# A change to a kernel

A Trainium2 kernel in raw Bass. Each change is traced through the code before it is run; then its result is given, and at the end why.

## The inputs

From the reference program:

~~~python
kernel_name = 'mk_gnn_ffn_d2_gnn_r8_33c9d3'
~~~

The reference program's inputs, by name, type and shape:

~~~text
x: float32 [6250, 256]
src: int32 [106250]
dst: int32 [106250]
L0_gnn_W1: float32 [256, 256]
L0_gnn_b1: float32 [256]
L0_gnn_W2: float32 [256, 256]
L0_gnn_b2: float32 [256]
L0_gnn_prelu_a: float32 []
L0_ffn_W_ih: float32 [1024, 256]
L0_ffn_W_hh: float32 [1024, 256]
L0_ffn_b_ih: float32 [1024]
L0_ffn_b_hh: float32 [1024]
L0_ffn_W_lin: float32 [2, 256]
L0_ffn_b_lin: float32 [2]
L0_ffn_fw_att: float32 [1, 256]
L0_ffn_bw_att: float32 [1, 256]
L1_gnn_W: float32 [8, 256, 32]
L1_gnn_a: float32 [8, 64]
L1_ffn_router_w1: float32 [256, 128]
L1_ffn_router_b1: float32 [128]
L1_ffn_router_w2: float32 [128, 6]
L1_ffn_router_b2: float32 [6]
L1_ffn_expert_w1: float32 [6, 256, 256]
L1_ffn_expert_b1: float32 [6, 256]
L1_ffn_expert_w2: float32 [6, 256, 256]
L1_ffn_expert_b2: float32 [6, 256]
L1_ffn_expert_w3: float32 [6, 256, 256]
L1_ffn_expert_b3: float32 [6, 256]
~~~

## The kernel

This version passes the check below. Parts that the changes do not touch are left out, as marked.

~~~python
from contextlib import ExitStack
import concourse.bass as bass
from concourse import mybir
F32 = mybir.dt.float32
I32 = mybir.dt.int32
ALU = mybir.AluOpType
ACT = mybir.ActivationFunctionType
AX = mybir.AxisListType
P = 128
N = 6250
D = 256
NB = 49
NP_ = NB * P
BG = 7
# ... lines 15 to 19 left out
NIT = 52
NT = NIT * TIT
# ... lines 22 to 24 left out
C = 125
# ... lines 26 to 28 left out
NEXP = 6
# ... lines 30 to 33 left out
STEPS = 56
NX = 4
# ... lines 36 to 39 left out
class Mem:
# ... lines 41 to 43 left out
    def sb(self, name, shape, dt=F32):
        return self.ctx.enter_context(self.nc.sbuf_tensor(name, shape, dt))
    def ps(self, name, shape, dt=F32):
        return self.ctx.enter_context(self.nc.psum_tensor(name, shape, dt))
    def sem(self, name):
        Mem.semaphores.append(self.nc.alloc_semaphore(name=name))
        return Mem.semaphores[-1]
# ... lines 51 to 56 left out
def stage_constants(nc, cst, io):
    with ExitStack() as ctx:
# ... lines 59 to 70 left out
        half = NT // 2
# ... lines 72 to 79 left out
        def _(pool):
            pool.iota(ii[:], [[1, P]], base=0, channel_multiplier=0).then_inc(iota_ok, 1)
            pool.iota(own_i[:], [[1, 1]], base=0, channel_multiplier=1).then_inc(iota_ok, 1)
# ... lines 83 to 91 left out
        def _(dve):
# ... lines 93 to 95 left out
            dve.tensor_copy(cst["iota"][:], ii[:]).then_inc(v, 1)
# ... lines 97 to 102 left out
            for h in range(2):
                dve.tensor_tensor(cst["rel"][:, 0, h * half:(h + 1) * half], dst_f[:, h * half:(h + 1) * half],
                                  ps[:, h, 0:half], ALU.subtract).then_inc(v, 1)
            dve.tensor_tensor(cst["rel"][:, 1, 0:NT].rearrange("p (g k) -> p g k", k=JT),
                              dst_f[:].rearrange("p (g k) -> p g k", k=JT),
                              ps[:, 2, 0:NJ].unsqueeze(2).to_broadcast([P, NJ, JT]), ALU.subtract).then_inc(v, 1)
            dve.tensor_tensor(span[:, 0:NJ - 1], heads[:, 1:NJ], heads[:, 0:NJ - 1], ALU.subtract).then_inc(v, 1)
# ... lines 110 to 112 left out
            dve.tensor_reduce(span[:, NJ:NJ + 1], span[:, 0:NJ], AX.X, ALU.max).then_inc(v, 1)
            dve.wait_ge(v, 12)
            dve.tensor_scalar(cst["wide"][:, 0:1], span[:, NJ:NJ + 1], float(P), None, ALU.is_ge).then_inc(v, 1)
            dve.tensor_scalar(cst["wide"][:, 1:2], span[:, NJ:NJ + 1], float(P), None, ALU.is_lt).then_inc(v, 1)
            dve.tensor_scalar(is_wide[:, 0:1], span[:, NJ:NJ + 1], float(P), None, ALU.is_ge).then_inc(v, 1)
            dve.tensor_scalar(is_wide[:, 1:2], span[:, NJ:NJ + 1], float(P), None, ALU.is_lt).then_inc(v, 1)
            dve.tensor_scalar(fixed[:], cst["iota"][0:1, 0:NJ], float(NB), float(P), ALU.min, ALU.mult).then_inc(v, 1)
# ... lines 120 to 124 left out
            dve.tensor_scalar(fixed[:], fixed[:], is_wide[:, 0:1], None, ALU.mult).then_inc(v, 1)
            dve.memset(cst["sel"][:, 0:1], 0.0).then_inc(v, 1)
            dve.tensor_tensor(apart[:, 1:NJ], first_f[:, 1:NJ], first_f[:, 0:NJ - 1], ALU.subtract).then_inc(v, 1)
            dve.wait_ge(v, 23)
            dve.scalar_tensor_tensor(out=fixed[:], in0=first_f[0:1, :], scalar=is_wide[:, 1:2], in1=fixed[:],
                                     op0=ALU.mult, op1=ALU.add).then_inc(v, 1)
            dve.tensor_scalar(cst["sel"][:, 1:NJ], apart[:, 1:NJ], own_p[:, 0:1], None, ALU.is_equal).then_inc(v, 1)
# ... lines 132 to 145 left out
def stage_row_pass(nc, cst, name, kind, table, to, degrees=None, w=None, bias=None, own=None, acc=None):
# ... lines 147 to 154 left out
    with ExitStack() as ctx:
# ... lines 156 to 173 left out
        if kind == "last":
            at_node = [m.sb(f"{name}_at_node{b}", [P, 2, D]) for b in range(2)]
            row = [m.sb(f"{name}_row{b}", [P, D]) for b in range(2)]
# ... lines 177 to 187 left out
        issue = m.sem(f"{name}_issue")
# ... lines 189 to 198 left out
        def _(sp):
# ... lines 200 to 205 left out
            def round_of(i, last):
                first = windows(mybir.EngineType.SP, RG * i, RG if last else RG + firsts_of)
                for u in range(RG):
# ... lines 209 to 217 left out
                    sp.dma_start(to[bass.ds(first[u], P), :], frm[:]).then_inc(stored, 16)
# ... lines 219 to 229 left out
        def _(pool):
            for t in range(NT):
                if t % G4 == 0:
                    pool.wait_ge(summed, t + G4)
                    pool.sem_inc(issue, 1)
# ... lines 235 to 238 left out
        def _(act):
# ... lines 240 to 248 left out
            with act.Fori(0, ROUNDS) as i:
                if kind == "last":
                    first = windows(mybir.EngineType.Activation, RG * i, RG)
                for u in range(RG):
# ... lines 253 to 257 left out
                    act.sem_inc(issue, 1)
# ... lines 259 to 262 left out
                    if turns:
# ... lines 264 to 268 left out
                        act.sem_inc(issue, 1)
# ... lines 270 to 272 left out
                    if kind == "mid":
                        act.wait_ge(made, g + 3)
                        act.wait_ge(stored, 16 * g + 16)
                        act.sem_inc(issue, 1)
# ... lines 277 to 280 left out
        def _(dve):
            dve.sem_inc(scaled, 2)
            def count_starts():
# ... lines 284 to 286 left out
                dve.tensor_scalar(none[:], deg[:], 0.0, float(EP), ALU.is_equal, ALU.mult).then_inc(deg_v, 1)
# ... lines 288 to 293 left out
                dve.tensor_tensor(upto[:], upto[:], total[:], ALU.subtract).then_inc(deg_v, 1)
# ... lines 295 to 298 left out
            def finish(g, b):
# ... lines 300 to 310 left out
                if kind == "edge":
                    dve.wait_ge(stored, per_store * g + per_store)
                    dve.tensor_scalar(x[b][:], raw[b][:, 0:D], inv[:, 0:1], None, ALU.mult).then_inc(scaled, 1)
# ... lines 314 to 348 left out
            def one_group(g, u):
                dve.tensor_tensor(onehot[:, u % OG], cst["iota"][:].unsqueeze(1).to_broadcast([P, JT, P]),
                                  cst["rel"][:, 1, bass.ds(JT * g, JT)].unsqueeze(2).to_broadcast([P, JT, P]),
                                  ALU.is_equal).then_inc(onehot_ready, 1)
# ... lines 353 to 372 left out
            def tiles_alone():
# ... lines 374 to 376 left out
                with dve.Fori(0, NT // 4) as i:
# ... lines 378 to 380 left out
                    for u in range(4):
                        t = 4 * i + u
                        dve.wait_ge(alone_added, t + 4)
                        dve.tensor_scalar(onehot[:, u, 0, :], cst["iota"][:], cst["rel"][:, 0, bass.ds(t, 1)], None,
                                          ALU.is_equal).then_inc(alone_ready, 1)
# ... lines 386 to 484 left out
def stage_over_sums(nc, cst, io, acc):
    with ExitStack() as ctx:
# ... lines 487 to 508 left out
        def _(dve):
# ... lines 510 to 512 left out
            for i in range(n):
                dve.wait_ge(made, i + 1)
                a = acc[:, 0:2, i * HC:(i + 1) * HC]
                dve.tensor_tensor(a, a, ps[i % 2][:, :, 0:HC], ALU.mult).then_inc(v, 1)
# ... lines 517 to 523 left out
def stage_nodes(nc, cst, name, make, steps, loads=(), norm=True, keep=None, keep_row=False, hT=None, proj=None,
                outs=(), rows_too=None):
    turns = proj is not None
    with ExitStack() as ctx:
# ... lines 528 to 530 left out
        row = [m.sb(f"{name}_row{u}", [P, BG, D]) for u in range(2)] if norm else pre
# ... lines 532 to 554 left out
        no = len(outs)
# ... lines 556 to 562 left out
        def _(sp):
# ... lines 564 to 573 left out
            def store_keep(g, u, n):
                if keep is not None:
                    sp.wait_ge(v, V0 + nv * g + (nv if keep_row else steps))
                    sp.dma_start(batch(keep, g), (row if keep_row else pre)[u][:]).then_inc(kept[u], 16)
                if rows_too is not None:
                    sp.wait_ge(v, V0 + nv * g + nv)
                    sp.dma_start(batch(rows_too, g), row[u][:]).then_inc(rows_kept[u], 16)
            if keep is not None or proj is not None:
                each_batch(sp, body)
            for u, count in ((0, NG - NG // 2), (1, NG // 2)):
                if keep is not None:
                    sp.wait_ge(kept[u], 16 * count + 16)
                if rows_too is not None:
                    sp.wait_ge(rows_kept[u], 16 * count + 16)
                if proj is not None:
                    sp.wait_ge(stored[u], 16 * no * count + 16)
# ... lines 590 to 635 left out
        def _(act):
# ... lines 637 to 643 left out
            def body(g, u, n):
                if hT is not None and not (isinstance(g, int) and g == NG - 1):
                    fix(g + 1, 1 - u)
                if norm:
                    act.wait_ge(v, V0 + nv * g + steps + 3)
# ... lines 649 to 664 left out
        def _(pe):
# ... lines 666 to 680 left out
            def body(g, u, n):
# ... lines 682 to 685 left out
                for b in range(BG + 1 if turns else 0):
                    if b < BG:
                        pe.wait_ge(turn_out, BG * g + (b if b >= 2 else 1))
                        for k in range(2):
                            ins = pe.transpose(psT[b % 2][:, k * P:(k + 1) * P], row[u][:, b, k * P:(k + 1) * P],
                                               cst["ident"][:])
                        ins.then_inc(turn, 1)
                    if b > 0 and proj is not None:
# ... lines 694 to 702 left out
def stage_load(nc, name, pairs):
    with ExitStack() as ctx:
# ... lines 705 to 707 left out
        def _(sp):
            for to, view in pairs:
                sp.dma_start(to if isinstance(to, bass.AP) else to[:], view).then_inc(done, 16)
# ... lines 711 to 743 left out
def stage_sweeps(nc, cst, mem, name, sweeps, skip=0, unless=None, blanks=None):
# ... lines 745 to 747 left out
    with ExitStack() as ctx:
# ... lines 749 to 766 left out
        if blanks is not None:
# ... lines 768 to 774 left out
        def only_if_needed(eng, program):
            if unless is None:
# ... lines 777 to 781 left out
        def _(pe):
            def from_inputs(step, u):
                for half in range(2):
                    for q, gate in enumerate(GATES):
                        col = gate * D + half * P
                        for kk in range(2):
                            pe.matmul(ps[u][half][:, q * C:(q + 1) * C], wih[:, kk, col:col + P],
                                      xs[:, kk, bass.ds(step, 1), :].rearrange("p a c -> p (a c)"),
                                      start=(q == 0 and kk == 0), stop=False, skip_group_check=True)
            def program():
                with pe.Fori(0, sweeps) as w:
                    with pe.Fori(0, LS // 2) as r:
                        for u in range(2):
                            from_inputs(2 * (r + R0) + u, u)
                            pe.wait_ge(h_ready[0], w * (LS + 1) + 2 * r + u + 1)
                            for half in range(2):
                                for q, gate in enumerate(GATES):
                                    col = gate * D + half * P
                                    pe.matmul(ps[u][half][:, q * C:(q + 1) * C], whh[:, 0, col:col + P], h[:, 0, :],
                                              start=False, stop=False, skip_group_check=True)
                            pe.wait_ge(h_ready[1], w * (LS + 1) + 2 * r + u + 1)
                            for half in range(2):
                                for q, gate in enumerate(GATES):
                                    col = gate * D + half * P
                                    ins = pe.matmul(ps[u][half][:, q * C:(q + 1) * C], whh[:, 1, col:col + P],
                                                    h[:, 1, :], start=False, stop=(q == 3), skip_group_check=True)
                                ins.then_inc(gates[half], 1)
# ... lines 809 to 812 left out
        def _(act):
            def program():
                with act.Fori(0, sweeps) as w:
                    with act.Fori(0, LS // 2) as r:
                        for u in range(2):
                            s = w * LS + 2 * r + u
                            for k in range(2):
                                act.wait_ge(gates[k], s + 1)
                                for q in (0, 1, 3, 2):
                                    to = qc[:, k, 0:C] if q == 3 else gs[:, k, q * C:(q + 1) * C]
                                    act.activation(to, ps[u][k][:, q * C:(q + 1) * C],
# ... lines 824 to 843 left out
        def _(dve):
            def program():
                with dve.Fori(0, sweeps) as w:
# ... lines 847 to 851 left out
                    with dve.Fori(0, LS // 2) as r:
                        for u in range(2):
                            s = w * LS + 2 * r + u
                            for k in range(2):
                                dve.wait_ge(acted[k], 4 * s + 3)
                                dve.tensor_tensor(pr[k][:], gs[:, k, 0:2 * C], qc[:, k, :], ALU.mult
# ... lines 858 to 861 left out
                            for k in range(2):
# ... lines 863 to 865 left out
                                dve.tensor_tensor(h[:, k, :], gs[:, k, 2 * C:3 * C], tc[k][:], ALU.mult
# ... lines 867 to 874 left out
                dve.tensor_tensor(dif[:], nxt[:], start[:], ALU.subtract).then_inc(loaded, 1)
                dve.wait_ge(loaded, 2 * sweeps + 1)
                dve.tensor_tensor(dif[:], dif[:], dif[:], ALU.mult).then_inc(judged, 1)
                dve.wait_ge(judged, 1)
                dve.tensor_reduce(far[:, 0:1], dif[:].rearrange("p k c -> p (k c)"), AX.X, ALU.max).then_inc(judged, 1)
                dve.wait_ge(far_turned, 1)
                dve.tensor_reduce(far[0:1, 1:2], ps_far[0:1, :], AX.X, ALU.max).then_inc(judged, 1)
# ... lines 882 to 885 left out
def stage_gated_sums(nc, cst, io, hist):
    TC = 500
    NC_ = 13
    with ExitStack() as ctx:
# ... lines 890 to 894 left out
        one = m.sb("one_row", [P, TC])
# ... lines 896 to 903 left out
        def _(sp):
            for to, frm in ((wl, io["W_lin"]), (bl, io["b_lin"].to_broadcast([P, 2])), (fw, io["fw"]), (bw, io["bw"])):
                sp.dma_start(to[:], frm).then_inc(w_in, 16)
# ... lines 907 to 918 left out
        def _(dve):
            dve.wait_ge(w_in, 64)
            for k in range(2):
                for l in range(2):
                    dve.tensor_copy(wlb[:, k, l, :], wl[:, k, l:l + 1].to_broadcast([P, P])).then_inc(spread, 1)
            dve.tensor_scalar(nbw[:], bw[:], -1.0, None, ALU.mult).then_inc(spread, 1)
            dve.memset(one[:], 1.0).then_inc(spread, 1)
            dve.wait_ge(spread, 6)
            for i, (a, b) in enumerate(cols):
# ... lines 928 to 934 left out
                dve.tensor_tensor(w[:, :, a:b], hist[:, :, a:b], gate[:, 0:n].unsqueeze(1).to_broadcast([P, 2, n]),
                                  ALU.mult).then_inc(v, 1)
                dve.wait_ge(v, 5 * i + 3)
                for k in range(2):
                    first = 0.0 if i == 0 else inc[:, k, a - 1:a]
                    dve.tensor_tensor_scan(inc[:, k, a:b], one[:, 0:n], w[:, k, a:b], first, ALU.mult, ALU.add
# ... lines 941 to 947 left out
            link(dve.tensor_tensor(w[:, :, 0:N], inc[:, :, 0:N], w[:, :, 0:N], ALU.subtract))
            for k in range(2):
                total = one[:, k:k + 1]
                link(dve.tensor_copy(total, inc[:, k, N - 1:N]))
                link(dve.tensor_scalar(inc[:, k, 0:N], inc[:, k, 0:N], total, nbw[:, k:k + 1], ALU.subtract, ALU.mult))
                link(dve.scalar_tensor_tensor(out=w[:, k, 0:N], in0=w[:, k, 0:N], scalar=fw[:, k:k + 1],
                                              in1=inc[:, k, 0:N], op0=ALU.mult, op1=ALU.add))
                link(dve.scalar_tensor_tensor(out=hist[:, k, 0:N], in0=hist[:, k, 0:N], scalar=2.0, in1=w[:, k, 0:N],
                                              op0=ALU.mult, op1=ALU.add))
CE = NIT * P
def stage_blank(nc, cst, blank, hist):
    with ExitStack() as ctx:
# ... lines 960 to 962 left out
        def _(dve):
# ... lines 964 to 966 left out
            for r in range(blank.shape[1]):
                dve.tensor_scalar(blank[:, r, D + 1:D + 2], cst["own_p"][:], float(NP_ + (r % 2) * P), None, ALU.add
# ... lines 969 to 997 left out
def stage_own_scores(nc, cst, io, s_seg, lines):
    R = 4
    with ExitStack() as ctx:
# ... lines 1001 to 1004 left out
        node = m.sb("ow_node", [P, CE + 2], I32)
        cut = [m.sb(f"ow_cut{c}", [P, CE]) for c in range(2)]
# ... lines 1007 to 1009 left out
        run, carry, init = m.sb("ow_run", [1, P]), m.sb("ow_carry", [1, P]), m.sb("ow_init", [P, 1])
# ... lines 1011 to 1015 left out
        issue, loaded, scattered = m.sem("ow_issue"), m.sem("ow_loaded"), m.sem("ow_scattered")
# ... lines 1017 to 1019 left out
        def _(sp):
            sp.dma_start(scores[:], s_seg.rearrange("(b p) h -> p b h", p=P)).then_inc(loaded, 16)
            for j in range(TIT):
                sp.dma_start(node[j * H8:(j + 1) * H8, :], io["dst_pieces"][j:j + 1, :].to_broadcast([H8, CE + 2])
# ... lines 1024 to 1034 left out
            to = lines[:, 0:3 * P].rearrange("(j i h) (c e) -> j c h i e", i=NIT, h=H8, c=3)
# ... lines 1036 to 1039 left out
            for c, (frm, step) in enumerate(((top, DONE), (cut[0], CUTS), (cut[1], CUTS))):
                sp.wait_ge(v, step)
                for j in range(TIT):
                    sp.dma_start(to[j, c], frm[j * H8:(j + 1) * H8, :].rearrange("h (i e) -> h i e", e=P)
# ... lines 1044 to 1067 left out
        def _(act):
            act.sem_inc(copied, R)
            with act.Fori(0, NIT // R) as r:
                for u in range(R):
                    act.wait_ge(turned, R * r + u + R + 1)
                    act.sem_inc(issue, 1)
                    act.activation(own[:, bass.ds((R * r + u) * P, P)], ps[u][:], ACT.Copy).then_inc(copied, 1)
        @block.vector
        def _(dve):
# ... lines 1077 to 1082 left out
            for c, k in ((0, 0), (1, 2)):
                link(dve.tensor_tensor(cut[c][:], node[:, 1:CE + 1], node[:, k:CE + k], ALU.not_equal))
                link(dve.tensor_scalar(cut[c][:], cut[c][:], -BIG, None, ALU.mult))
            for c in range(2):
                link(dve.tensor_reduce(least[:, :, c], cut[c][:].rearrange("p (i e) -> p i e", e=P), AX.X, ALU.min))
# ... lines 1088 to 1090 left out
            link(dve.tensor_reduce(ends[:, 1:2], cut[0][:], AX.X, ALU.min))
# ... lines 1092 to 1109 left out
def stage_attention(nc, cst, io, table, lines, acc):
# ... lines 1111 to 1113 left out
    with ExitStack() as ctx:
        m = Mem(nc, ctx)
        rows = m.sb("at_rows", [P, RB * TIT, W])
        ids = [m.sb(f"at_ids{i}", [P, TIT], I32) for i in range(2)]
# ... lines 1118 to 1120 left out
        line, run = m.sb("at_line", [1, 2, P]), m.sb("at_run", [1, P])
# ... lines 1122 to 1144 left out
        summed, added = m.sem("at_summed"), m.sem("at_added")
        forth_done = m.sem("at_forth_done")
        faded = m.sem("at_faded")
        issue = m.sem("at_issue")
# ... lines 1149 to 1176 left out
        def _(pool):
            with pool.Fori(0, NIT // RB) as r:
                for u in range(RB):
                    pool.wait_ge(ids_in[u % 2], 32 * r + 16 * (u // 2) + 16)
                    for t in range(TIT):
                        if t % G4 == 0:
                            pool.wait_ge(summed, AHEAD * r + TIT * u + t + G4)
                            pool.sem_inc(issue, 1)
# ... lines 1185 to 1188 left out
        def _(act):
            def prepare(n, u, step):
                if step == 5:
                    act.wait_ge(rows_in[u], 4 * TIT * (n - u) + 16 * TIT)
                    act.wait_ge(pe_turned, TURNS * n + 1)
                    act.sem_inc(issue, 1)
# ... lines 1195 to 1210 left out
            def group(n, u, left):
                act.wait_ge(ex_ready, n + 2)
                for t in range(TIT):
                    if t % G4 == 0:
                        act.wait_ge(summed, TIT * n + t + AHEAD - G4)
                        act.sem_inc(issue, 1)
                        at = t % (2 * G4)
                        act.activation(spread[:, at:at + G4], ex[u][:, t:t + G4, :].unsqueeze(3)
                                       .to_broadcast([P, G4, H8, P // H8]), ACT.Copy).then_inc(spread_ready, G4)
# ... lines 1220 to 1225 left out
        def _(dve):
            dve.memset(acc[:], 0.0).then_inc(added, 2)
# ... lines 1228 to 1232 left out
            def prepare(n, b, step):
# ... lines 1234 to 1243 left out
                if step == 7:
# ... lines 1245 to 1248 left out
                    link(dve.scalar_tensor_tensor(out=z[:], in0=z[:], scalar=0.2, in1=z[:], op0=ALU.mult, op1=ALU.max))
# ... lines 1250 to 1278 left out
                if step == 15:
# ... lines 1280 to 1284 left out
                    mark(dve.tensor_tensor(fade[:, 0:1], init[0:H8, 0:1], top[0:H8, 0:1], ALU.subtract))
                    link(dve.tensor_tensor(z[:], z[:], top[:], ALU.subtract))
                    mark(dve.tensor_scalar(fade[:, 0:1], fade[:, 0:1], 0.0, None, ALU.min))
                    assert at[0] == NV, at[0]
            def program(joint):
# ... lines 1290 to 1293 left out
                def weigh_and_place(n, u, t):
                    rv = rows[:, TIT * u + t:TIT * u + t + G4, 0:D].rearrange("p t (h d) -> p t h d", h=H8)
                    dve.tensor_tensor(rv, rv, ex[u][:, t:t + G4, :].unsqueeze(3).to_broadcast([P, G4, H8, D // H8]),
                                      ALU.mult).then_inc(weighted, G4)
# ... lines 1298 to 1300 left out
                    dve.tensor_tensor(onehot[:, at:at + G4, :], cst["iota"][:].unsqueeze(1).to_broadcast([P, G4, P]),
                                      rel[:, bass.ds(TIT * n + t, G4)].unsqueeze(2).to_broadcast([P, G4, P]),
                                      ALU.is_equal).then_inc(onehot_ready, G4)
                weigh_and_place(0, 0, 0)
                def group(n, u, left):
                    for t in range(TIT):
                        if t % G4 == 0 and t + G4 < TIT:
                            weigh_and_place(n, u, t + G4)
                        elif t % G4 == 0 and left:
                            dve.wait_ge(ex_ready, n + 3)
                            weigh_and_place(n + 1, (u + 1) % RB, 0)
                        if t % (4 * joint) == 0:
                            _, first = nc.values_load_multi_w_load_instructions(
                                cst["first"][0:1, int(joint > 1),
                                             bass.ds((TIT // joint) * n + t // joint, min(4, TIT // joint))],
                                engines=[mybir.EngineType.DVE], min_val=0, max_val=NP_ - 1)
                        if left == 2:
                            prepare(n + 2, u % 2, t)
                        if t == joint - 1:
                            dve.wait_ge(ex_ready, n + 2)
                            dve.wait_ge(added, (TIT // joint) * n + 2)
                            a = acc[:, :, bass.ds(first[0], 1)]
                            dve.tensor_tensor(a, a, factor[:, u, :].unsqueeze(2), ALU.mult).then_inc(faded, 1)
                        if t % joint == joint - 1:
                            g = t // joint
                            dve.wait_ge(summed, TIT * n + t + AHEAD + 1)
                            dve.wait_ge(added, (TIT // joint) * n + g + 2)
                            dve.wait_ge(faded, n + 1)
                            a = acc[:, :, bass.ds(first[g % 4], P)]
                            dve.tensor_tensor(a, a, part[g % 2][:, :, 0:P], ALU.add).then_inc(added, 1)
# ... lines 1331 to 1333 left out
        def _(pe):
# ... lines 1335 to 1358 left out
            def program(joint):
# ... lines 1360 to 1363 left out
                def group(n, u, left):
                    for t in range(TIT):
# ... lines 1366 to 1373 left out
                        if t % joint == 0:
                            pe.wait_ge(added, (TIT // joint) * n + g + 1)
# ... lines 1376 to 1388 left out
def stage_route(nc, cst, io, f_d, xs_d, plan, weights):
    with ExitStack() as ctx:
        m = Mem(nc, ctx)
        f = [[m.sb(f"ro_f{u}{k}", [P, BG, RW]) for k in range(2)] for u in range(2)]
        rw1, rb1, rw2, rb2 = m.sb("rw1", [P, 2, P]), m.sb("rb1", [P, 1]), m.sb("rw2", [P, NEXP]), m.sb("rb2", [1, NEXP])
        fT, rh = m.sb("ro_fT", [P, 2, BC]), m.sb("ro_rh", [P, BC])
        lg, pr, oh1, oh2, key, both, place = (m.sb(f"ro_{n}", [P, BG, NEXP])
                                              for n in ("lg", "pr", "oh1", "oh2", "key", "both", "place"))
        s = [m.sb(f"ro_s{i}", [P, BG, 1]) for i in range(8)]
        base, taken = m.sb("ro_base", [P, NEXP]), m.sb("ro_taken", [P, BG + 1, NEXP])
        token = m.sb("ro_token", [P, BG])
        pos_f = m.sb("ro_pos_f", [P, BG, 2])
        pos = [m.sb(f"ro_pos{u}", [P, BG, 2], I32) for u in range(2)]
# ... lines 1402 to 1407 stand in the diff
        w_in, experts_in = m.sem("ro_w_in"), m.sem("ro_experts_in")
        f_in = [m.sem(f"ro_f_in{u}") for u in range(2)]
        turned, copied = m.sem("ro_turned"), m.sem("ro_copied")
        mixed_in, bent = m.sem("ro_mixed_in"), m.sem("ro_bent")
        lgs, v, expd, picked, ranked = (m.sem(f"ro_{n}") for n in ("lgs", "v", "expd", "picked", "ranked"))
        placed, planned = m.sem("ro_placed"), m.sem("ro_planned")
        scattered = [m.sem(f"ro_scattered{u}") for u in range(2)]
        block = ctx.enter_context(nc.Block())
# ... lines 1416 to 1418 left out
        def _(sp):
            for to, frm in ((rw1, rows2(io["rw1"])), (rb1, io["rb1"]), (rw2, io["rw2"]), (rb2, io["rb2"])):
                sp.dma_start(to[:], frm).then_inc(w_in, 16)
            for g in range(NG):
# ... lines 1423 to 1426 left out
                if g == 1:
                    for to, frm in weights:
                        sp.dma_start(to, frm).then_inc(experts_in, 16)
            sp.wait_ge(experts_in, 16 * len(weights))
            for u, count in ((0, NG - NG // 2), (1, NG // 2)):
                sp.wait_ge(scattered[u], 32 * BG * count)
# ... lines 1433 to 1463 left out
        def _(pe):
            pe.wait_ge(w_in, 64)
            for g in range(NG):
# ... lines 1467 to 1487 left out
                for b in range(BG):
                    pe.matmul(psl[:, b * NEXP:(b + 1) * NEXP], rh[:, b * P:(b + 1) * P], rw2[:], start=True, stop=False)
                    ins = pe.matmul(psl[:, b * NEXP:(b + 1) * NEXP], cst["ones"][0:1, :], rb2[:], start=False, stop=True)
# ... lines 1491 to 1498 left out
        def _(dve):
            dve.tensor_scalar(base[:], cst["iota"][:, 0:NEXP], float(REG), None, ALU.mult).then_inc(v, 1)
            iota = cst["iota"][:, 0:NEXP].unsqueeze(1).to_broadcast([P, BG, NEXP])
            def wide(t):
                return t[:].to_broadcast([P, BG, NEXP])
            for g in range(NG):
# ... lines 1505 to 1512 left out
                def pick(first, val, oh):
                    link(dve.tensor_tensor(key[:], pr[:], wide(val), ALU.not_equal))
                    link(dve.tensor_scalar(key[:], key[:], 64.0, None, ALU.mult))
                    link(dve.tensor_tensor(key[:], key[:], iota, ALU.add))
                    link(dve.tensor_reduce(first[:], key[:], AX.X, ALU.min))
                    link(dve.tensor_tensor(oh[:], iota, wide(first), ALU.is_equal))
                dve.wait_ge(lgs, g + 1)
                link(dve.tensor_copy(lg[:], psl[:, 0:BG * NEXP].rearrange("p (b e) -> p b e", b=BG)))
                link(dve.tensor_reduce(s[0][:], lg[:], AX.X, ALU.max))
                link(dve.tensor_tensor(lg[:], lg[:], wide(s[0]), ALU.subtract))
                dve.wait_ge(expd, 2 * g + 1)
                link(dve.tensor_reduce(s[1][:], pr[:], AX.X, ALU.add))
                link(dve.reciprocal(s[1][:], s[1][:]))
                link(dve.tensor_tensor(pr[:], pr[:], wide(s[1]), ALU.mult))
                link(dve.tensor_reduce(s[2][:], pr[:], AX.X, ALU.max))
                pick(s[3], s[2], oh1)
                link(dve.scalar_tensor_tensor(out=pr[:], in0=oh1[:], scalar=-4.0, in1=pr[:], op0=ALU.mult,
                                              op1=ALU.add))
                link(dve.tensor_reduce(s[6][:], pr[:], AX.X, ALU.max))
                mark(dve.tensor_scalar(token[:], cst["iota"][:, g * BG:(g + 1) * BG], float(P), cst["own_p"][:, 0:1],
                                       ALU.mult, ALU.add))
                link(dve.tensor_tensor(s[4][:], s[6][:], s[2][:], ALU.subtract))
# ... lines 1535 to 1544 left out
                mark(dve.tensor_tensor(f[u][1][:, :, D:D + 1], s[5][:], s[0][:], ALU.mult))
                for k in range(2):
                    mark(dve.tensor_copy(f[u][k][:, :, D + 1:D + 2], token[:].unsqueeze(2)))
# ... lines 1548 to 1553 left out
                for k, oh in enumerate((oh1, oh2)):
                    link(dve.tensor_tensor(key[:], oh[:], place[:], ALU.mult))
                    link(dve.tensor_reduce(pos_f[:, :, k:k + 1], key[:], AX.X, ALU.add))
# ... lines 1557 to 1564 left out
            def step(ins):
                at[0] += 1
                ins.then_inc(planned, 1)
                dve.wait_ge(planned, at[0])
            S2 = STEPS + NX
            step(dve.tensor_tensor(upto[:], taken[0:1, BG, :], base[0:1, :], ALU.subtract))
            step(dve.tensor_tensor(more[:], upto[:].unsqueeze(2).to_broadcast([1, NEXP, REG // T2]),
                                   cst["by_tile"][0:1, 0:REG // T2].unsqueeze(1).to_broadcast([1, NEXP, REG // T2]),
                                   ALU.is_gt))
            step(dve.tensor_reduce(nt[:].unsqueeze(2), more[:], AX.X, ALU.add))
            step(dve.tensor_tensor_scan(upto[:], cst["ones"][0:1, 0:NEXP], nt[:], 0.0, ALU.mult, ALU.add))
            steps = cst["iota"][0:1, 0:S2]
            step(dve.tensor_tensor(past[:], steps.unsqueeze(2).to_broadcast([1, S2, NEXP]),
                                   upto[:].unsqueeze(1).to_broadcast([1, S2, NEXP]), ALU.is_ge))
# ... lines 1579 to 1584 stand in the diff
                                          op1=ALU.add))
            step(dve.tensor_scalar(row[:], row[:], float(NEXP * REG), None, ALU.min))
            step(dve.tensor_scalar(expert[:], expert[:], float(NEXP - 1), None, ALU.min))
            step(dve.tensor_copy(plan["row"][:], row[:]))
            step(dve.tensor_copy(plan["expert"][:], expert[:]))
def stage_experts(nc, cst, xs_d, plan, allw, out):
    with ExitStack() as ctx:
        m = Mem(nc, ctx)
        cur = [m.sb(f"ex_w{u}", [P, WT]) for u in range(2)]
        x = [m.sb(f"ex_x{u}", [P, 2, RW]) for u in range(NX)]
        gate = [m.sb(f"ex_gate{u}", [P, 2]) for u in range(2)]
        xT, h1, h2, y = ([m.sb(f"ex_{n}{u}", [P, 2, T2]) for u in range(2)] for n in ("xT", "h1_", "h2_", "y"))
        ids = [m.sb(f"ex_ids{u}", [P, 2], I32) for u in range(2)]
        psT = [m.ps(f"ex_psT{u}", [P, 2, T2]) for u in range(2)]
        ps1 = [m.ps(f"ex_ps1{u}", [P, 2, T2]) for u in range(2)]
        ps2 = [m.ps(f"ex_ps2{u}", [P, 2, T2]) for u in range(2)]
        psy = [m.ps(f"ex_psy{u}", [P, 2, D]) for u in range(2)]
        x_in = [m.sem(f"ex_x_in{u}") for u in range(NX)]
        turned, xT_ready = m.sem("ex_turned"), m.sem("ex_xT_ready")
        w12_ready, w3_ready = m.sem("ex_w12_ready"), m.sem("ex_w3_ready")
# ... lines 1605 to 1611 stand in the diff
                                                            min_val=0, max_val=top)[1]
        @block.sync
        def _(sp):
            def load(first, u):
                sp.dma_start(x[u][:], xs_d[bass.ds(first, T2), :].rearrange("(c p) w -> p c w", p=P)
                             ).then_inc(x_in[u], 16)
            first = load_plan("row", mybir.EngineType.SP, 0, NX, NEXP * REG)
            for u in range(NX):
                load(first[u], u)
            with sp.Fori(0, STEPS // NX) as i:
                first = load_plan("row", mybir.EngineType.SP, NX * i + NX, NX, NEXP * REG)
                for u in range(NX):
                    sp.wait_ge(gated, NX * i + u + 1)
                    sp.sem_inc(issue, 1)
                    sp.wait_ge(turned, NX * i + u + 1)
                    sp.sem_inc(issue, 1)
# ... lines 1628 to 1649 stand in the diff
            act.sem_inc(h1_ready, 4)
            act.sem_inc(h2_ready, 4)
            def take(s, u):
                act.wait_ge(turned, s + 1)
                act.wait_ge(l1, s + 1)
                act.sem_inc(issue, 1)
                act.activation(xT[u][:], psT[u][:], ACT.Copy).then_inc(xT_ready, 1)
            def bend(s, u, ps, to, made, ready, used, col):
                act.wait_ge(used, s + 1)
                act.wait_ge(made, s + 3)
                act.sem_inc(issue, 1)
                for half in range(2):
                    act.activation(to[u][:, half, :], ps[u][:, half, :], ACT.Relu,
                                   bias=cur[u][:, col + half:col + half + 1]).then_inc(ready, 1)
            take(0, 0)
            bend(0, 0, ps1, h1, l1, h1_ready, l3, B1)
            with act.Fori(0, STEPS // 2) as i:
# ... lines 1667 to 1672 left out
        def _(dve):
# ... lines 1674 to 1685 left out
            e = load_plan("expert", mybir.EngineType.DVE, 0, 2, NEXP - 1)
            copy12(0, 0, e[0])
            copy12(1, 1, e[1])
            copy3(0, 0, e[0])
            def steps_of(i):
                e = load_plan("expert", mybir.EngineType.DVE, NX * i + 1, NX + 1, NEXP - 1)
                for q in range(NX):
                    s, u = NX * i + q, q % 2
                    copy3(s + 1, 1 - u, e[q])
# ... lines 1695 to 1701 stand in the diff
                    dve.tensor_copy(gate[u][:], x[q][:, :, D:D + 1].rearrange("p c w -> p (c w)")
                                    ).then_inc(gated, 1)
                    dve.wait_ge(l3, s + 3)
                    dve.tensor_tensor(y[u][:], psy[u][:], cur[u][:, B3:B3 + D].unsqueeze(1).to_broadcast([P, 2, D]),
                                      ALU.add).then_inc(biased, 1)
                    dve.wait_ge(biased, s + 1)
                    dve.wait_ge(ids_ready, s + 1)
                    dve.wait_ge(gated, s + 1)
                    for c in range(2):
                        ins = dve.tensor_scalar(y[u][:, c, :], y[u][:, c, :], gate[u][:, c:c + 1], None, ALU.mult)
                    ins.then_inc(y_ready, 1)
            steps_of(0)
            with dve.Fori(1, STEPS // NX) as i:
                steps_of(i)
        @block.tensor
        def _(pe):
# ... lines 1718 to 1720 left out
            def turn(s, u, q, count):
                pe.wait_ge(x_in[q], count)
# ... lines 1723 to 1727 left out
            def layer(s, u, ps, at, src, ready_in, need, free, made):
                pe.wait_ge(ready_in, need)
                pe.wait_ge(free, 2 * s + 2)
                for half in range(2):
                    for k in range(2):
                        col = at + k * D + half * P
                        ins = pe.matmul(ps[u][:, half, :], cur[u][:, col:col + P], src[u][:, k, :], start=(k == 0),
# ... lines 1735 to 1741 left out
            with pe.Fori(0, STEPS // NX) as i:
                for q in range(NX):
                    s, u = NX * i + q, q % 2
                    turn(s + 1, 1 - u, (q + 1) % NX, 16 * i + 16 + 16 * ((q + 1) // NX))
# ... lines 1746 to 1755 left out
def build(nc, io, out):
# ... lines 1757 to 1759 left out
    with ExitStack() as ctx:
        m = Mem(nc, ctx)
        cst = {
            "ident": m.sb("ident", [P, P]), "before": m.sb("before", [P, P]), "iota": m.sb("iota", [P, P]), "ones": m.sb("ones", [P, P]),
            "rel": m.sb("rel", [P, 2, NT + 2]), "first": m.sb("first", [1, 2, NT], I32),
            "wide": m.sb("wide", [1, 2], I32),
            "sel": m.sb("sel", [P, NJ]), "window": m.sb("window", [1, NJ], I32), "ids": m.sb("ids", [P, NT], I32),
            "own_p": m.sb("own_p", [P, 1]), "by_tile": m.sb("by_tile", [1, REG // T2]),
            "slope": m.sb("slope", [P, 1]), "start": m.sb("run_start", [P, NB], I32), "runs": dram("runs", (EP, H8)),
        }
        cst["loads"] = [("slope", io["prelu_a"].to_broadcast([P, 1])), ("ids", io["srcT"])]
# ... lines 1771 to 1775 left out
        with ExitStack() as lctx:
            acc = Mem(nc, lctx).sb("acc", [P, 3, NP_ + P])
            hist = acc[:, 0:2, 0:NP_]
            with ExitStack() as gctx:
# ... lines 1780 to 1782 left out
                stage_load(nc, "gw", [(w1, rows2(io["W1T"])), (w2, rows2(io["W2T"])),
                                      (b1, io["b1"].to_broadcast([P, D])), (b2, io["b2"].to_broadcast([P, D])),
# ... lines 1785 to 1793 left out
            with ExitStack() as sctx:
                sm = Mem(nc, sctx)
                mem = {"wih": sm.sb("wih", [P, 2, 4 * D]), "whh": sm.sb("whh", [P, 2, 4 * D]),
# ... lines 1797 to 1799 left out
                       "start": sm.sb("start", [P, 4, C]), "settled": sm.sb("settled", [1, 1], I32), "hist": hist}
# ... lines 1801 to 1817 left out
                            outs=[(h_t, 0, D + H8), (s_seg, D + H8, D + 2 * H8)])
        with ExitStack() as ectx:
            em = Mem(nc, ectx)
            lines = dram("score_lines", (NT * H8, 3 * P + 2))
            stage_own_scores(nc, cst, io, s_seg, lines)
            acc = em.sb("acc_att", [P, 3, NP_ + P])
            stage_attention(nc, cst, io, h_t, lines, acc)
            stage_over_sums(nc, cst, io, acc)
            stage_nodes(nc, cst, "n5", make_x2, 1, loads=[x2_d], keep=out[0:NP_, :], hT=acc, rows_too=f_d)
# ... lines 1827 to 1833 stand in the diff
            weights += [(allw[:, e, B3:B3 + D], io["eb3"][:, e, :].to_broadcast([P, D])) for e in range(NEXP)]
            stage_route(nc, cst, io, f_d, xs_d, plan, weights)
            stage_experts(nc, cst, xs_d, plan, allw, out)
def layout(z):
    import numpy as np
    a = {k: np.asarray(v) for k, v in z.items()}
    src = np.concatenate([a["src"], np.zeros(EP - E, np.int32)]).reshape(NT, P)
    dst = np.concatenate([a["dst"], np.full(EP - E, NP_ - 1, np.int32)]).reshape(NT, P)
    tiles = lambda t: np.ascontiguousarray(t.reshape(NIT, TIT, P).transpose(0, 2, 1))
    row = lambda v: np.ascontiguousarray(v.reshape(1, -1))
# ... lines 1844 to 1849 left out
    halves = lambda w: np.ascontiguousarray(w.reshape(NEXP, 2, P, D).transpose(2, 0, 1, 3))
    cols2 = lambda b: np.ascontiguousarray(b.reshape(NEXP, 2, P).transpose(2, 0, 1))
    return {
# ... lines 1853 to 1860 left out
        "b_lin": row(a["L0_ffn_b_lin"]), "fw": half_cols(a["L0_ffn_fw_att"]), "bw": half_cols(a["L0_ffn_bw_att"]),
# ... lines 1862 to 1867 left out
        "rb1": a["L1_ffn_router_b1"].reshape(P, 1), "rw2": a["L1_ffn_router_w2"], "rb2": row(a["L1_ffn_router_b2"]),
# ... lines 1869 to 1871 left out
        "b1": row(a["L0_gnn_b1"]), "b2": row(a["L0_gnn_b2"]),
# ... lines 1873 to 1885 left out
~~~

## The check

Each version is built for the chip and then run in the instruction-level simulator with its race detector on. The run must end, and the outputs must be finite and agree with the reference within bounds. A version can fail by a data race, a semaphore race, a deadlock, NaN or inf, wrong values, a read of memory that it has not written, or a refusal by the build. The simulator fills memory that was never written with NaN and refuses most reads of bytes that still belong to an earlier tile. The race detector takes semaphore waits and drains, with what follows from them, as order. Queue order serves between TensorE's matmuls and transposes, except in the row-tile case below; on another engine it does not order a compute instruction's write after an earlier compute instruction's read, whatever the distance. It also counts as data races, when nothing orders them, two engines on one PSUM bank and 32-partition quadrant, reads included; two matmuls from different row tiles of one tiling mode into one bank and quadrant; and two Pool instructions in which different Q7 cores both read or both write the same 16 partitions, the cores being counted from each operand's start partition. A wait on an engine's compute instruction covers its earlier compute instructions. Most reads of SBUF or PSUM bytes last written under another tensor's name are refused, padding included.

## Change 1, to the kernel above

~~~diff
--- before.py
+++ after.py
@@ -1402,6 +1402,8 @@
         more, nt, upto = m.sb("ro_more", [1, NEXP, REG // T2]), m.sb("ro_nt", [1, NEXP]), m.sb("ro_upto", [1, NEXP])
         past, past_nt = m.sb("ro_past", [1, STEPS + NX, NEXP]), m.sb("ro_past_nt", [1, STEPS + NX, NEXP])
         expert, tile, row = (m.sb(f"ro_{n}", [1, STEPS + NX]) for n in ("expert", "tile", "row"))
+        odd, half = m.sb("ro_odd", [1, STEPS + NX]), m.sb("ro_half", [1, STEPS + NX])
+        twice, evens = m.sb("ro_twice", [1, (STEPS + NX) // 2]), m.sb("ro_evens", [1, STEPS + NX, (STEPS + NX) // 2])
         psT = [m.ps(f"ro_psT{i}", [P, 512]) for i in range(2)]
         psh = [m.ps(f"ro_psh{i}", [P, 512]) for i in range(2)]
         psl, psc = m.ps("ro_psl", [P, 512]), m.ps("ro_psc", [P, 2, BG * NEXP])
@@ -1579,6 +1581,14 @@
             step(dve.tensor_reduce(expert[:].unsqueeze(2), past[:], AX.X, ALU.add))
             step(dve.tensor_tensor(past_nt[:], past[:], nt[:].unsqueeze(1).to_broadcast([1, S2, NEXP]), ALU.mult))
             step(dve.tensor_reduce(tile[:].unsqueeze(2), past_nt[:], AX.X, ALU.add))
+            step(dve.tensor_scalar(twice[:], cst["iota"][0:1, 0:S2 // 2], 2.0, None, ALU.mult))
+            step(dve.tensor_tensor(evens[:], tile[:].unsqueeze(2).to_broadcast([1, S2, S2 // 2]),
+                                   twice[:].unsqueeze(1).to_broadcast([1, S2, S2 // 2]), ALU.is_gt))
+            step(dve.tensor_reduce(half[:].unsqueeze(2), evens[:], AX.X, ALU.add))
+            step(dve.tensor_tensor(odd[:], tile[:], half[:], ALU.subtract))
+            for to, count in (("even", half), ("odd", odd)):
+                step(dve.tensor_scalar(count[:], count[:], 32.0, 32.0, ALU.mult, ALU.max))
+                step(dve.tensor_copy(plan[to][:], count[:]))
             step(dve.tensor_tensor(tile[:], steps, tile[:], ALU.subtract))
             step(dve.tensor_scalar(row[:], expert[:], float(REG), None, ALU.mult))
             step(dve.scalar_tensor_tensor(out=row[:], in0=tile[:], scalar=float(T2), in1=row[:], op0=ALU.mult,
@@ -1605,7 +1615,7 @@
         l1, h1_ready, l2, h2_ready, l3 = (m.sem(f"ex_{n}") for n in ("l1", "h1_ready", "l2", "h2_ready", "l3"))
         ids_ready, gated = m.sem("ex_ids_ready"), m.sem("ex_gated")
         biased, y_ready = m.sem("ex_biased"), m.sem("ex_y_ready")
-        added, issue = m.sem("ex_added"), m.sem("ex_issue")
+        added, issue = [m.sem(f"ex_added{u}") for u in range(2)], m.sem("ex_issue")
         block = ctx.enter_context(nc.Block())
         def load_plan(name, eng_type, at, n, top):
             return nc.values_load_multi_w_load_instructions(plan[name][0:1, bass.ds(at, n)], engines=[eng_type],
@@ -1628,22 +1638,30 @@
                     load(first[u], u)
             for u in range(NX):
                 sp.wait_ge(x_in[u], 16 * (STEPS // NX + 1))
-            sp.wait_ge(added, 32 * STEPS)
+            for u in range(2):
+                sp.wait_ge(added[u], 16 * STEPS)
         @block.gpsimd
         def _(pool):
-            def add(s, u):
+            def add(s, u, even=None, odd=None):
                 pool.wait_ge(y_ready, s + 3)
-                if not (isinstance(s, int) and s == 0):
-                    pool.wait_ge(added, 32 * s)
                 pool.sem_inc(issue, 1)
+                if even is not None:
+                    pool.wait_ge(added[0], even)
+                    pool.sem_inc(issue, 1)
+                    pool.wait_ge(added[1], odd)
+                    pool.sem_inc(issue, 1)
+                elif u == 1:
+                    pool.wait_ge(added[0], 32)
                 for c in range(2):
                     pool.indirect_dma_start(out, bass.IndirectOffsetOnAxis(ids[u][:, c:c + 1], 0), y[u][:, c, :],
-                                            None, compute_op=ALU.add).then_inc(added, 16)
+                                            None, compute_op=ALU.add).then_inc(added[u], 16)
             for u in range(2):
                 add(u, u)
             with pool.Fori(1, STEPS // 2) as i:
+                even = load_plan("even", mybir.EngineType.Pool, 2 * i, 2, 16 * STEPS)
+                odd = load_plan("odd", mybir.EngineType.Pool, 2 * i, 2, 16 * STEPS)
                 for u in range(2):
-                    add(2 * i + u, u)
+                    add(2 * i + u, u, even[u], odd[u])
         @block.scalar
         def _(act):
             act.sem_inc(xT_ready, 2)
@@ -1695,7 +1713,7 @@
                     copy12(s + 2, u, e[q + 1])
                     dve.wait_ge(x_in[q], 16 * i + 16)
                     if not (isinstance(i, int) and i == 0 and q < 2):
-                        dve.wait_ge(added, 32 * s - 32)
+                        dve.wait_ge(added[u], 32 * (NX // 2 * i + q // 2))
                         dve.sem_inc(issue, 1)
                     dve.tensor_copy(ids[u][:], x[q][:, :, D + 1:D + 2].rearrange("p c w -> p (c w)")
                                     ).then_inc(ids_ready, 1)
@@ -1827,7 +1845,7 @@
         with ExitStack() as ectx:
             em = Mem(nc, ectx)
             allw = em.sb("allw", [P, NEXP, WT])
-            plan = {n: em.sb(f"plan_{n}", [1, STEPS + NX], I32) for n in ("row", "expert")}
+            plan = {n: em.sb(f"plan_{n}", [1, STEPS + NX], I32) for n in ("row", "expert", "even", "odd")}
             weights = [(allw[:, e, at:at + 2 * D].rearrange("p (k n) -> p k n", k=2), io[n][:, e])
                        for e in range(NEXP) for n, at in (("ew1", W1), ("ew2", W2), ("ew3", W3))]
             weights += [(allw[:, :, at:at + 2], io[n]) for n, at in (("eb1", B1), ("eb2", B2))]
~~~

### Trace

**Step 1. The hunks in order.**
- stage_route allocations: adds `odd`, `half` [1,60], `twice` [1,30] and `evens` [1,60,30], all fp32 in SBUF.
- stage_route planning: computes two wait thresholds per step and copies them to `plan["even"]` and `plan["odd"]`.
- stage_experts: semaphore `added` becomes `added[0]` and `added[1]`, one per step parity.
- SP tail: waits 16*56 = 896 on each.
- Pool `add`: the full wait `added >= 32*s` is gone. Loaded thresholds replace it for s >= 2, and `added[0] >= 32` for s = 1.
- DVE: the wait before overwriting `ids[u]` becomes `added[u] >= 32 * (NX // 2 * i + q // 2)`.
- build: `plan` gains two int32 [1,60] tiles.

**Step 2. Are the new operands legal, and written before they are read?**
`twice` = 2*iota over 30 columns, giving 0..58. `evens[s,j]` = tile[s] > 2j, reduced over j, so `half` = ceil(tile/2). `odd` = tile - half = floor(tile/2). Everything is DVE work on SBUF partition 0, with matching shapes. Each instruction goes through `step`, whose `dve.wait_ge(planned, at[0])` closes the same-engine read-after-write. `tile` is read before its own overwrite by `steps - tile`, and that read is waited for as well. Growth is 7200 + 2*240 + 120 bytes in the route stage and 480 in the plan. That is small, and the total cannot be formed from the printed lines. Both new plan tiles are written in full over 60 columns under their own names.

**Step 3. What do the thresholds mean?**
`past[s,e]` is s >= upto[e], so `tile[s]` sums the tiles of experts already finished. It is the first step of the current expert. The thresholds are 32*ceil(start/2) and 32*floor(start/2), each at least 32. With start = 9, even steps 0,2,4,6,8 give 160 and odd steps 1,3,5,7 give 128. Both are right. The pool loop runs i = 1..27 and reads columns 2i, 2i+1: 2,3 first, 28,29 in the middle (i = 14), 54,55 last, all inside 60. The largest possible start is below 56, so each threshold stays within the limit 16*56 = 896.

**Step 4. Can the DVE overwrite `ids[u]` or `y[u]` while an add still reads them?**
For s = 4i+q the wait is 32*(s//2). At s = 2 it is added[0] >= 32, which is step 0. At s = 3 it is added[1] >= 32, step 1. At s = 30 it is 480, the 15 even steps 0..28. At s = 55 it is 864, the 27 odd steps 1..53. In each case every earlier add from the same buffer has landed. The `int` test skips only s = 0,1. The buffers are protected.

**Step 5. Can a partial count meet a wait?**
The Trainium skill's DMA page warns that two DMAs in flight on one semaphore can fill each other's count. Before step s is issued, `y_ready >= s+3` follows the DVE wait that all earlier same-parity steps are done. On the other parity only step s-1 may be in flight. If start = s, the threshold needs the full count including s-1. If start < s, the threshold asks only for steps already known complete. At s = 4 with start 0, step 3 may be in flight on added[1], but 32 from step 1 was already complete. The wait at s = 1 on `added[0] >= 32` precedes any step-2 increment. The SP tail needs 28*32 = 896 per parity, exactly the final value. No mixed count passes a wait, and no wait is unsatisfiable.

**Step 6. May two steps of one expert add at the same time?**
Such steps now overlap: with start 0, step 3 waits only for steps 0 and 1, while step 2 may be in flight. A token has two picks, and the second is taken after `oh1` lowers the first by 4, so the experts differ. A token therefore appears at most once per expert, and tiles of one expert name different rows of `out`. Padding lies only in an expert's last tile, so earlier full tiles of it do not name the dump rows. Steps of different experts are ordered by `start`. For real expert tiles the relaxed order holds.

**Step 7. What of the steps after the last expert?**
Assignments number 2*49*128 = 12544 = 49*256. With `T2` = 2*P = 256 (`x` is [P,2,RW], loaded from T2 rows), six rounded-up experts need fewer than 49+6 tiles, hence at most 54. Steps 54 and 55 are therefore always past the end, and usually several more are.

For these, all six entries of `past` are 1: `tile` = total and `expert` = 6 before its clamp. Then `row` = 6*REG + 256*(s-total), cut by `ALU.min` to `float(NEXP * REG)`. Every trailing step loads the same 256 rows of `xs_d`, so it gets the same `ids`. The blank builder gives such rows the ids `NP_ + (r % 2) * P` plus own_p, the spare rows of `out`.

**Step 8. Is step 55 ordered after step 54?**
Take total = 54. For both, even = 32*27 = 864 and odd = 864. Step 54 is on added[0] and would bring it from 864 to 896. Step 55 waits for added[0] >= 864, met before step 54 lands, and added[1] >= 864, which is steps 1..53. The DVE wait for step 55 is added[1] >= 864 too. Nothing waits for added[0] = 896 until the SP tail. The removed `added >= 32*s`, 1760 at s = 55, was the only line that ordered them. With total = 52 the same holds for 52 against 53, and so on.

Both steps then run `compute_op=ALU.add` on the same rows of `out`. Pool issue order does not help: the DMA page says that an accumulate reads its destination and writes it later with nothing holding the bytes, and that only the completion semaphore orders it.

**Step 9. Could the detector overlook this?**
The two adds of one step, c = 0 and c = 1, were already unordered and passed. A whole-tensor view of `out` would have flagged them. The alternation `(r % 2) * P` keeps their dump rows apart, which suggests that rows are compared. If indirect writes were not compared at all, the version would pass, since the dump rows lie beyond the NP_ node rows. The printed lines cannot settle this.

**Step 10. Forecast.**
Thresholds, buffer reuse and counts hold. The fault is in the trailing blank steps, whose threshold stays at `total` while all of them accumulate into the same spare rows. It exists for every routing and should be reported as a data race in DRAM. Wrong values are unlikely, because the node rows stay ordered. The remaining chance of passing rests on the detector's treatment of indirect adds.

Verdict before the run: it fails with a data race (chance of passing: 34 in 100).

### Result

The version failed with a data race.

~~~text
RaceCondition: Single-core race (core 0)
READ(out) without proper synchronization with prior op WRITE(out) that updates ex_added0 to 848, but this READ only waited on ex_added0 >= 832. Both are SDMA packets (numbered per (queue, engine) ring, over the whole run, in the order their producers registered them): prior is packet #4432 on SWDGE queue 0 (qPoolDynamic) engine 0; current is packet #4434 on SWDGE queue 0 (qPoolDynamic) engine 0: same ring (engine 0), but no packet from #4432 up to (not including) #4434 carries DMB, and a bit on the later packet itself orders nothing before it. Remedy: DMB on the earlier packet (or one between  [cut]
Prior Instruction I-30045 :  PL DMACopy out=[dt.float32@out_set:[[256, 6528], [1, 256]]] in=[dt.float32@ex_y0_set:[[512, 128], [1, 256]], dt.int32@ex_ids0_set:[[2, 128], [1, 1]], R[Pool_last_index_30043]] queue=qPoolDynamic mode=Copy oob_is_err=True cce_op=AluOpType.add single_packet=False ant_dge_precooked=False  update:S[ex_added0]+=16
Current Instruction I-30059 :  PL DMACopy out=[dt.float32@out_set:[[256, 6528], [1, 256]]] in=[dt.float32@ex_y1_set:[[512, 128], [1, 256]], dt.int32@ex_ids1_set:[[2, 128], [1, 1]], R[Pool_last_index_30057]] queue=qPoolDynamic mode=Copy oob_is_err=True cce_op=AluOpType.add single_packet=False ant_dge_precooked=False  update:S[ex_added1]+=16
~~~

## Trying a fix

Step 8 found it. 832 is 32*26, even steps 0 to 50; 848 is the first add of step 52. The reader, through `ex_y1`, is likely step 53, with total 52. Blank steps need their own number as start. The message is cut after its remedy begins.

~~~diff
--- before.py
+++ after.py
@@ -1582,9 +1582,11 @@
             step(dve.tensor_tensor(past_nt[:], past[:], nt[:].unsqueeze(1).to_broadcast([1, S2, NEXP]), ALU.mult))
             step(dve.tensor_reduce(tile[:].unsqueeze(2), past_nt[:], AX.X, ALU.add))
+            step(dve.tensor_tensor(odd[:], steps, past[:, :, NEXP - 1], ALU.mult))
+            step(dve.tensor_tensor(odd[:], odd[:], tile[:], ALU.max))
             step(dve.tensor_scalar(twice[:], cst["iota"][0:1, 0:S2 // 2], 2.0, None, ALU.mult))
-            step(dve.tensor_tensor(evens[:], tile[:].unsqueeze(2).to_broadcast([1, S2, S2 // 2]),
+            step(dve.tensor_tensor(evens[:], odd[:].unsqueeze(2).to_broadcast([1, S2, S2 // 2]),
                                    twice[:].unsqueeze(1).to_broadcast([1, S2, S2 // 2]), ALU.is_gt))
             step(dve.tensor_reduce(half[:].unsqueeze(2), evens[:], AX.X, ALU.add))
-            step(dve.tensor_tensor(odd[:], tile[:], half[:], ALU.subtract))
+            step(dve.tensor_tensor(odd[:], odd[:], half[:], ALU.subtract))
             for to, count in (("even", half), ("odd", odd)):
                 step(dve.tensor_scalar(count[:], count[:], 32.0, 32.0, ALU.mult, ALU.max))
~~~

Past the last expert, `past[:, :, NEXP - 1]` is 1, so the maximum yields s; elsewhere it leaves `tile`. Step 53 then waits for added[0] >= 864, which includes step 52. At step 55 the thresholds are 896 and 864, within the limit 896 and already issued. `tile` still feeds `row`, and no space is added. Real expert steps keep their overlap. The remaining risk is a later fault that the stopped run had not reached. Chance of passing: 90 in 100.

The patched version passed the check.

The run confirms the patched thresholds in the simulator only, the version not having been run on a chip. The patch cures the fault: each blank step now waits for all earlier adds. It gives up only the overlap between blank steps; steps of one real expert may still overlap. The run does not show the total, which the try inferred as 52. The printed code shows no other place to mend.

## Why change 1 failed

The deciding rule is in the message (same ring, no order) and in the Trainium skill's DMA page: an accumulate into bytes that an earlier DMA also writes needs that DMA's semaphore, or a write can be lost. Before the change, `pool.wait_ge(added, 32 * s)` gave every step after the first that order. On a chip additions to the spare rows could be lost. Whether any checked value would change is not run; the node rows stay ordered.

The trace in hindsight. Steps 7 and 8 decided it: trailing steps share one blank block, and the threshold stops at `total`. Step 8 named 52 against 53 for total = 52, which fits the message.

The result settles step 9's doubt: accumulating indirect DMAs are compared. That rows are compared fits the patched version, where the two adds of one step, and steps of one expert, remain unordered. Step 7's ids for blank rows rested partly on left-out lines; the patched version changes the thresholds of blank steps alone and passes, which supports them. Steps 4 to 6 describe code that the patched version keeps. One sentence of step 5 is false at s = 2 with start 0 or 1: the minimum of 32 then makes the wait on `added[1]` ask for step 1, which may still be in flight, though start < s. Since 32 is the full count of step 1, no partial count meets that wait.

To carry over. When a full wait between accumulating scatters is replaced by data-dependent thresholds, work out the threshold for the padding steps past the last real group too, and check whether those steps share destination rows.
